# A change to a kernel

A Trainium2 kernel in raw Bass. Each change is traced through the code before it is run; then its result is given, and at the end why.

## The inputs

From the reference program:

~~~python
kernel_name = 'mk_prb_d1_jaxref_r4_b799e8'
~~~

The reference program's inputs, by name, type and shape:

~~~text
L0_attn_x: float32 [16, 1024, 256]
L0_attn_Wq: float32 [256, 256]
L0_attn_bq: float32 [256]
L0_attn_Wk: float32 [256, 256]
L0_attn_bk: float32 [256]
L0_attn_Wv: float32 [256, 256]
L0_attn_bv: float32 [256]
L0_attn_Wo: float32 [256, 256]
L0_attn_bo: float32 [256]
L0_attn_token_positions: int32 [512]
L0_ffn_W_fc: float32 [1024, 256]
L0_ffn_W_proj: float32 [256, 1024]
~~~

## The kernel

This version passes the check below. Parts that the changes do not touch are left out, as marked.

~~~python
from contextlib import ExitStack
import numpy as np
import concourse.bass as bass
from concourse import mybir
F32, F32R, BF16, I32 = mybir.dt.float32, mybir.dt.float32r, mybir.dt.bfloat16, mybir.dt.int32
ALU, ACT, AX = mybir.AluOpType, mybir.ActivationFunctionType, mybir.AxisListType
P = 128
B, S, D = 16, 1024, 256
H, DK, F = 16, 16, 1024
NF = DK // 2
THETA, LN_EPS, SCALE = 10000.0, 1e-5, 1.0 / DK ** 0.5
BETA, THRESHOLD, STEPS = 0.9, 1.0, 5
NT = S // P
G = 512
NG = S // G
KD = D // P
NFT = F // P
NTILE = H // 2
NQUAD = H // 4
VW = DK + 1
MASKED = -1e30
BOUND_HALF = 131 / 256
HEADROOM = 60.0 / SCALE
GAP_LIMIT = (64.0 / SCALE + HEADROOM) / (BOUND_HALF + 0.5)
UNITS = [((0, 0),), ((1, 0), (3, 0)), ((2, 0), (6, 1)), ((0, 1),), ((4, 1),), ((5, 1), (7, 1)), ((1, 1),), ((2, 1),),
         ((3, 1),)]
assert sorted(x for u in UNITS for x in u) == [(kt, g) for kt in range(NT) for g in range(NG) if (g + 1) * G > kt * P]
NU = len(UNITS)
NUNIT = NQUAD * NU
NSLOT = 2
NSTEP = NUNIT // 2
NFC = NG * NFT
HB = 4
def first_query(kt, g):
    return max(kt * P, g * G)
def width(kt, g):
    return (g + 1) * G - first_query(kt, g)
def column(n, seg):
    return sum(width(*x) for x in UNITS[n % NU][:seg])
assert all(column(n, len(UNITS[n])) == G for n in range(NU))
def diagonals(n):
    return [column(n, seg) for seg, (kt, g) in enumerate(UNITS[n % NU]) if kt // (G // P) == g]
RUNS = {2: ((0, 0), (1, 0), (1, 1), (2, 0)), 3: ((3, 0), (4, 0)), 4: ((5, 0), (5, 1), (6, 0)), 5: ((7, 0), (8, 0), (2, 1)),
        6: ((9, 0), (10, 0), (10, 1), (11, 0)), 7: ((12, 0), (13, 0)), 8: ((14, 0), (14, 1), (15, 0)),
        9: ((16, 0), (17, 0), (11, 1))}
RUN_AT = {n + h * NSTEP // 2: [(u + 2 * NU * h, seg) for u, seg in run] for h in range(2) for n, run in RUNS.items()}
WEIGHED = [x for n in sorted(RUN_AT) for x in RUN_AT[n]]
NSEG = len(WEIGHED)
assert len(set(WEIGHED)) == NSEG == NQUAD * sum(map(len, UNITS))
LAST_RUN = RUN_AT.pop(NSTEP)
BUFFER = (0, 1, 2, 3, 4, 0, 1, 3, 4, 0, 1, 2, 3, 0, 1, 0, 3, 0, 1, 0, 2, 3, 4, 0, 1, 3, 4, 0, 1, 2, 3, 0, 1, 0, 3, 1)
NPB = 1 + max(BUFFER)
BEFORE = [max(m for m in range(n - NUNIT, n) if BUFFER[m % NUNIT] == BUFFER[n]) for n in range(NUNIT)]
WEIGHED_BY = [1 + max(n for n, (m, seg) in enumerate(WEIGHED) if m == u) for u in range(NUNIT)]
GROUP_END = {}
for place, (u, seg) in enumerate(WEIGHED):
    GROUP_END[u // NU, UNITS[u % NU][seg][1]] = place + 1
GROUP_START = [0] + list(GROUP_END.values())[:-1]
assert list(GROUP_END) == [(q, g) for q in range(NQUAD) for g in range(NG)]
NUMER_AT = {n: end for n, run in RUN_AT.items() for end in GROUP_END if WEIGHED[GROUP_END[end] - 1] == run[-1]}
NUMER_AT[0] = (NQUAD - 1, NG - 1)
assert len(NUMER_AT) == NQUAD * NG
MASKS_BEFORE = [sum(bool(diagonals(m)) for m in range(n)) for n in range(NUNIT + 1)]
NMASK = MASKS_BEFORE[-1]
V_AT = {0: (0, 1)}
V_EARLY = {1: (2, 3)}
T_AT = {1: (0, 1, 2), 2: (3,)}
QK_AT = {2: ((0, 0), (0, 1)), 3: ((1, 0), (1, 1)), 4: ((2, 0), (2, 1)), 5: ((3, 0), (3, 1))}
O_AT = {3: 0, 4: 1, 5: 2, 6: 3}
NORM_AT = 7
MLP = ({10: 5}, {10: 3}, {6: 0, 7: 1, 8: 2, 9: 4, 11: 7, 12: 8, 13: 10, 14: 11, 15: 13, 16: 14},
       {8: (0,), 9: (1, 2), 10: (4,), 11: (5, 6), 12: (7,), 13: (8, 9), 14: (10,), 15: (11, 12), 16: (13,), 17: (14, 15)},
       {8: 3, 10: 6, 12: 9, 14: 12, 16: 15})
MLP_FIRST = tuple({n: x for n, x in t.items() if (max(x) if isinstance(x, tuple) else x) < NFT} for t in MLP)
MLP_FINAL = ({}, {}, {3: 8, 4: 9, 5: 10, 6: 11, 10: 14, 12: 15},
             {7: (8,), 8: (9,), 9: (10,), 11: (11,), 12: (12,), 13: (13,), 14: (14,), 15: (15,)}, {7: 12, 8: 13})
for tables, items in ((MLP, range(NFC)), (MLP_FIRST, range(NFT)), (MLP_FINAL, range(NFT, NFC))):
    assert sorted([*tables[0].values(), *tables[2].values(), *tables[4].values()]) == list(items)
    assert sorted([*tables[1].values(), *sum(tables[3].values(), ())]) == list(items)
def mlp_of(first, final):
    return MLP_FIRST if first else MLP_FINAL if final else MLP
DIVIDE_LAST, INVERT_LAST, INVERT_AT, DIVIDE_AT = 3, 1, 11, 14
LOW_QK_AT = {4: 0, 5: 1, 6: 2, 7: 3}
SUM_QK_AT = HIGH_QK_AT = {3: 0, 4: 1, 5: 2, 6: 3}
Y0_AT, Y1_AT, Y_FINAL_AT = 12, 17, 15
SPIKES_HERE = {8 + 2 * a + part: (a, part) for a in range(2) for part in range(2)}
SPIKES_FINAL = {16 + a: a for a in range(2)}
SPIKES_NEXT = {14 + 2 * a + part: (a, part) for a in range(2) for part in range(2)}
BIAS_HERE_AT, BIAS_NEXT_AT = 2, 13
STATS_AT = {10: range(0, 4), 11: range(4, 8)}
VAR_AT, ROOT_AT = 11, 12
XN_AT, XN_FIRST = {16: range(0, 4), 17: range(4, 8)}, {13: range(NT)}
def spike_thresholds():
    f = np.float32
    def count(y):
        mem, spikes = f(0), 0
        for _ in range(STEPS):
            reset = f(mem - f(THRESHOLD) > 0)
            mem = f(f(f(BETA) * mem + y) - reset * f(THRESHOLD))
            spikes += bool(mem - f(THRESHOLD) > 0)
        return spikes
    edges = []
    for n in range(1, STEPS + 1):
# ... lines 104 to 108 left out
        edges.append(float(lo))
    return edges
def layer_kernel(nc, x, wqk, bqk, wv, bv, wfc, wproj, wo, bo, tables, consts, selectors, out):
    edges = spike_thresholds()
    with ExitStack() as ctx:
        KB = 1024
        def here():
            return (nc.sbuf_base + 31) // 32 * 32
        def sb(name, shape, dt=F32):
            return ctx.enter_context(nc.sbuf_tensor(name, shape, dt))
        def over(name, shape, dt, at):
            return nc.alloc_sbuf_tensor_at(name, shape, dt, offset=at)
        probs_at = here()
        probs = [sb(f"probs{i}", [P, 4, G]) for i in range(NPB)]
# ... lines 123 to 126 left out
        h_at = [rot_at + 4 * KB * n for n in range(HB)]
        h_sq = [over(f"h_sq{i}", [P, G], F32, at) for i, at in enumerate(h_at)]
        h_hi = [over(f"h_hi{i}", [P, G], F32R, at + 2 * KB) for i, at in enumerate(h_at)]
        h_lo = [over(f"h_lo{i}", [P, G], F32R, at) for i, at in enumerate(h_at)]
        y_sb = sb("y_sb", [P, 2, G])
        xn_at = here()
# ... lines 133 to 136 left out
        k_ring = sb("k_ring", [P, 2, 2, S], F32R)
        wqk_hi, wqk_lo = sb("wqk_hi", [P, KD, 4 * P], F32R), sb("wqk_lo", [P, KD, 4 * P], F32R)
        wv_hi, wv_lo = sb("wv_hi", [P, KD, D], F32R), sb("wv_lo", [P, KD, D], F32R)
        wfc_hi, wfc_lo = sb("wfc_hi", [P, KD, F], F32R), sb("wfc_lo", [P, KD, F], F32R)
        wproj_hi, wproj_lo = sb("wproj_hi", [P, NFT, D], F32R), sb("wproj_lo", [P, NFT, D], F32R)
        wo_sb = sb("wo_sb", [P, KD, D])
        table = sb("table", [P, 2, S])
        xT_hi, xT_lo = sb("xT_hi", [P, KD, S], F32R), sb("xT_lo", [P, KD, S], F32R)
        v_sb = sb("v_sb", [P, NT, H, VW])
        attn_at = here()
        attn = sb("attn", [P, KD, S])
        numer_at = here()
        numer = [sb(f"numer{i}", [P, S]) for i in range(2)]
# ... lines 150 to 157 left out
        wqk_in, wv_in, wfc_in, wproj_in = (
            over(n, shape, F32, at) for n, shape, at in (
                ("wqk_in", [P, KD, 4 * P], numer_at), ("wv_in", [P, KD, D], recip_at),
                ("wfc_in", [P, KD, F], attn_at), ("wproj_in", [P, NFT, D], probs_at)))
        sel_in = over("sel_in", [P, 5 * H], F32, probs_at + 8 * KB)
        bv_rep = over("bv_rep", [P, KD, P], F32, probs_at + 16 * KB)
        const = sb("const", [P, 2 * P])
        ident, causal = const[:, 0:P], const[:, P:2 * P]
# ... lines 166 to 168 left out
        bqk_sb, neg_bqk = sb("bqk_sb", [P, 4]), sb("neg_bqk", [P, 4])
        bv_sb, bo_sb = sb("bv_sb", [P, KD]), sb("bo_sb", [P, D])
        stats = sb("stats", [P, NT, 6])
        mean, var, mean_gap, rstd = (sb(n, [P, NT]) for n in ("mean", "var", "mean_gap", "rstd"))
# ... lines 173 to 177 left out
        recip_dram = nc.dram_tensor("recip_dram", [KD, H // KD, S], F32, kind="Internal").ap()
        qk_dram = nc.dram_tensor("qk_dram", [B, 2, 2, 2, P, S], F32, kind="Internal").ap()
        shift_dram = nc.dram_tensor("shift_dram", [B, 2, NTILE, S], F32, kind="Internal").ap()
        acc_dram = nc.dram_tensor("acc_dram", [B, S, D], F32, kind="Internal").ap()
        pair = [ctx.enter_context(nc.psum_tensor(f"pair{i}", [P, 2, G], F32)) for i in range(4)]
        pv_bank = pair[2][:, 0, :]
        bank_a, bank_b, bank_c = pair[2][:, 1, :], pair[3][:, 0, :], pair[3][:, 1, :]
        v_bank = (bank_a, bank_b, bank_c, bank_a)
        xT_bank = (bank_b, bank_c, bank_a, bank_b)
        qk_bank = ((bank_c, bank_a), (bank_b, bank_c), (bank_b, bank_c), (bank_b, bank_c))
        o_bank = (bank_a, bank_a, bank_a, bank_b)
        end_bank = (bank_a, bank_b, bank_c, pair[0][:, 0, :])
        final_bank = (bank_b, bank_c, bank_b, bank_c)
        norm_bank, first_norm_bank = bank_c, pair[1][:, 0, :]
        fc_bank, proj_bank = bank_a, (bank_b, bank_c)
        bias_bank = pair[0][:, 0, 0:D]
        def sem(name):
            return ctx.enter_context(nc.semaphore(name))
        w_in = [sem(f"w_in_{n}") for n in ("qk", "v", "fc", "proj")]
        w_hi, w_lo = ([sem(f"w_{part}_{n}") for n in ("qk", "v", "fc", "proj")] for part in ("hi", "lo"))
        warm = sem("warm")
        consts_in, table_in, bias_in, wo_in = sem("consts_in"), sem("table_in"), sem("bias_in"), sem("wo_in")
        cleared, consts_done = sem("cleared"), sem("consts_done")
        bias_rep, bias_ps, bias_done = sem("bias_rep"), sem("bias_ps"), sem("bias_done")
        x_in = sem("x_in")
        stats_done, var_done = sem("stats_done"), sem("var_done")
        ln_step, vec_step = sem("ln_step"), sem("vec_step")
        rstd_done, xn_done = sem("rstd_done"), sem("xn_done")
        xT_ps, xT_hi_done, xT_lo_done = sem("xT_ps"), sem("xT_hi_done"), sem("xT_lo_done")
        qk_ps, rot_even, rot_done, rot_sum = sem("qk_ps"), sem("rot_even"), sem("rot_done"), sem("rot_sum")
        plane_hi, plane_lo, sq_done = sem("plane_hi"), sem("plane_lo"), sem("sq_done")
        planes_out = [sem("planes_out0"), sem("planes_out1")]
        ring_in = [sem("ring_in0"), sem("ring_in1")]
        v_ps, v_copied = sem("v_ps"), sem("v_copied")
        wo_ps, out_done = sem("wo_ps"), sem("out_done")
        fin_in = [sem(f"fin_in{n}") for n in range(4)]
        out_sent = [sem(f"out_sent{n}") for n in range(4)]
        norm_ps, bound_step, shift_used, gap_done, gap_max, flag_done = (
            sem(n) for n in ("norm_ps", "bound_step", "shift_used", "gap_done", "gap_max", "flag_done"))
        gap_clear, low_done, round_done = sem("gap_clear"), sem("low_done"), sem("round_done")
        shift_out = sem("shift_out")
        max_ps, max_done, max_step = sem("max_ps"), sem("max_done"), sem("max_step")
        exact_done, exact_out = sem("exact_done"), sem("exact_out")
        exact_ring = [sem("exact_ring0"), sem("exact_ring1")]
        fc_ps, relu_done, sq_h, h_hi_done, h_lo_done, proj_done = (
            sem(n) for n in ("fc_ps", "relu_done", "sq_h", "h_hi_done", "h_lo_done", "proj_done"))
        y_copied, spike_step, acc_done = sem("y_copied"), sem("spike_step"), sem("acc_done")
        rs_in, acc_out = ([sem(f"{n}{i}") for i in range(2)] for n in ("rs_in", "acc_out"))
        rs_biased = sem("rs_biased")
        scores_ps, exp_done, mask_done, pv_done = (
            sem(n) for n in ("scores_ps", "exp_done", "mask_done", "pv_done"))
        numer_done = sem("numer_done")
        numer_in = [sem("numer_in0"), sem("numer_in1")]
        denom_in, recip_done = sem("denom_in"), sem("recip_done")
        recip_out, recip_in, attn_done = sem("recip_out"), sem("recip_in"), sem("attn_done")
        NMAX = H * NT
        QMAX = NMAX // NQUAD
        RING_DMAS = 2 * 3 * 2 + 1
        stood = sem("stood")
        def alone(eng, s, value):
            eng.wait_ge(s, value)
            eng.sem_inc(stood, 1)
        block = ctx.enter_context(nc.Block())
        def items_before(b, again):
            return (b + 1) * NFC - (0 if again else NFT)
        def halves_before(b, again):
            return (b + 1) * NG - (0 if again else 1)
        def first_item(b, first, final, again):
            return 0 if first else items_before(b, again) - (NFT if final else 0)
        def half_of(b, g, first, final, again):
            return g if first else halves_before(b, again) + g - (1 if final else 0)
        @block.sync
        def _(sp):
            def rows(t, d):
                return t[d].rearrange("(t p) d -> p t d", p=P)
            sp.dma_start(xn[:, :, :], rows(x, 0)).then_inc(x_in, 16)
            sp.dma_start(const[:, :], consts).then_inc(consts_in, 16)
            sp.dma_start(bqk_sb[:, :], bqk).then_inc(consts_in, 16)
# ... lines 256 to 263 left out
            def load_x(nb, d):
                alone(sp, norm_ps, nb + 1)
                sp.dma_start(xn[:, :, :], rows(x, d)).then_inc(x_in, 16)
            def store_planes(nb, d, u):
                g, is_k = u // 2, u % 2
                alone(sp, plane_hi, nb * 4 + u + 1)
                alone(sp, plane_lo, nb * 4 + u + 1)
                for lo, src in enumerate((planes[u % 2][:, :, :].bitcast(F32), rot_b[u % 2][:, :, :])):
                    sp.dma_start(qk_dram[d, is_k, lo, :, :, g * G:(g + 1) * G].rearrange("e p s -> p e s"), src
                                 ).then_inc(planes_out[u % 2], 16)
            def ring(d, quad, landed):
                slot, tiles = quad % 2, slice(2 * quad, 2 * quad + 2)
                for is_k, dst in enumerate((q_ring, k_ring)):
                    for part in range(3):
                        lo = int(part == (1 if is_k else 2))
                        for eo in range(2):
                            sp.dma_start(dst[2 * part + eo:P:NF, slot, :, :].bitcast(F32),
                                         qk_dram[d, is_k, lo, eo].rearrange("(r t) s -> r t s", t=NTILE)[:, tiles, :]
                                         ).then_inc(landed, 16)
                sp.dma_start(q_ring[6:P:64, slot, :, :].bitcast(F32), shift_dram[d, :, tiles, :]).then_inc(landed, 16)
            def load_ring(b, d, quad, used):
                if used is not None:
                    alone(sp, scores_ps, used)
                ring(d, quad, ring_in[quad % 2])
            def store_shift(d, landed):
                for g in range(NG):
                    sp.dma_start(shift_dram[d].rearrange("h t s -> (h t) s")[:, g * G:(g + 1) * G],
                                 shift[g * H:(g + 1) * H, :].bitcast(F32)).then_inc(landed, 16)
            def load_rs(b, d, g, used, again):
                for a in range(2):
                    if used:
                        alone(sp, acc_out[a], (b * 2 + g + again) * 16)
                    sp.dma_start(rs[a][:, :, :], rows(x, d)[:, 4 * g + 2 * a:4 * g + 2 * a + 2, :]).then_inc(rs_in[a], 16)
            def store_acc(b, d, g, a, again):
                alone(sp, acc_done, (b * 2 + g + again) * 2 + a + 1)
                sp.dma_start(rows(acc_dram, d)[:, 4 * g + 2 * a:4 * g + 2 * a + 2, :], rs[a][:, :, :]
                             ).then_inc(acc_out[a], 16)
            def load_back():
                for a in range(2):
                    alone(sp, acc_out[a], B * 2 * 16)
                    alone(sp, out_sent[2 + a], 16)
                    sp.dma_start(rs[a][:, :, :], rows(out, 0)[:, 4 + 2 * a:6 + 2 * a, :]).then_inc(rs_in[a], 16)
            def store_back():
                for a in range(2):
                    alone(sp, acc_done, B * 4 + a + 1)
                    sp.dma_start(rows(out, 0)[:, 4 + 2 * a:6 + 2 * a, :], rs[a][:, :, :]).then_inc(acc_out[a], 16)
            def load_fin(b, d, again):
                for a in range(2):
                    alone(sp, acc_out[a], (b * 2 + 2 + again) * 16)
                alone(sp, attn_done, b * KD + KD)
                for n in range(4):
                    sp.dma_start(fin[n][:, :, :], rows(acc_dram, d)[:, 2 * n:2 * n + 2, :]).then_inc(fin_in[n], 16)
            def store_out(b, d, n):
                alone(sp, out_done, b * 4 + n + 1)
                sp.dma_start(rows(out, d)[:, 2 * n:2 * n + 2, :], fin[n][:, :, :]).then_inc(out_sent[n], 16)
            def gather(b, quad, last):
                k, base = quad // 2, quad % 2 * 64
                if last and quad % 2 == 0:
                    alone(sp, wo_ps, b * 4)
                alone(sp, numer_done, (b * NQUAD + quad) * 2 + 2)
                sp.dma_start(denom[base // 2:base // 2 + 32, :], numer[quad % 2][DK:P:32, :]).then_inc(denom_in, 16)
                for i in range(4):
                    sp.dma_start(attn[base + DK * i:base + DK * (i + 1), k, :],
                                 numer[quad % 2][32 * i:32 * i + DK, :]).then_inc(numer_in[k], 16)
# ... lines 328 to 340 left out
            def exact(nb, d):
                for quad in range(1, NQUAD):
                    if quad > 1:
                        alone(sp, max_ps, d * (NMAX + 1) + (quad - 1) * QMAX)
                    ring(d, quad, exact_ring[quad % 2])
                alone(sp, exact_done, d + 1)
                store_shift(d, exact_out)
                alone(sp, exact_out, (d + 1) * NG * 16)
                ring(d, 0, exact_ring[0])
# ... lines 350 to 409 left out
            def last_output(b, d, again):
                gather(b, 3, True)
                spread_recip(b, 1, True)
                load_fin(b, d, again)
                for n in range(4):
                    store_out(b, d, n)
                for n in range(4):
                    alone(sp, out_sent[n], (b + 1) * 16)
# ... lines 418 to 428 left out
            with sp.If(loose > 0):
                with sp.Fori(B, 2 * B) as b:
                    sp.sem_inc(round_done, 1)
                    sp.dma_start(xn[:, :, :], rows(x, b - B)).then_inc(x_in, 16)
                    interval(b - 1, False, False, True, False, again=True)
                    exact(b, b - B)
# ... lines 435 to 437 left out
        def _(pool):
            def chained(ins):
                ins.then_inc(ln_step, 1)
            pool.memset(neg_half[:, :], -0.5).then_inc(warm, 1)
            pool.memset(ln_b[:, :], 1.0).then_inc(warm, 1)
# ... lines 443 to 447 left out
            LN_OPS = 5
# ... lines 449 to 462 left out
            def low_weight(n):
                hi, lo, whole = ((wfc_hi, wfc_lo, wfc_in), (wproj_hi, wproj_lo, wproj_in))[n - 2]
                pool.wait_ge(w_hi[n], 1)
                pool.tensor_tensor(lo[:, :, :], whole[:, :, :], hi[:, :, :].bitcast(F32), ALU.subtract).then_inc(w_lo[n], 1)
            def add_bias(b, g, a, again):
                pool.wait_ge(rs_in[a], (b * 2 + g + again + 1) * 16)
                for t in range(2):
                    ins = pool.tensor_tensor(rs[a][:, t, :], rs[a][:, t, :], bo_sb[:, :], ALU.add)
                ins.then_inc(rs_biased, 1)
            def sum_qk(nb, u):
                pool.wait_ge(rot_done, nb * 4 + u + 1)
                pool.tensor_tensor(rot[u % 2][:, :, :], rot[u % 2][:, :, :], rot_b[u % 2][:, :, :], ALU.add
                                   ).then_inc(rot_sum, 1)
            def widest_gap():
                alone(pool, gap_done, B)
                pool.partition_all_reduce(gap_all[:, :], gap[:, :], NG * H, bass.bass_isa.ReduceOp.max
                                          ).then_inc(gap_max, 1)
            def h_low(item, i):
                pool.wait_ge(h_hi_done, item + i + 1)
                pool.tensor_tensor(h_lo[i % HB][:, :], h_sq[i % HB][:, :], h_hi[i % HB][:, :].bitcast(F32),
                                   ALU.subtract).then_inc(h_lo_done, 1)
            def mask(b, n):
                at = diagonals(n)
                alone(pool, exp_done, (b * NUNIT + n) * 2 + 2)
                for m in at:
                    view = probs[BUFFER[n]][:, :, m:m + P]
                    ins = pool.affine_select(view, view, [[0, 4], [1, P]], ALU.is_ge, 0.0, base=0, channel_multiplier=-1)
                ins.then_inc(mask_done, 1)
            def interval(b, att, last, more, norm, first=False, final=False, again=False):
                nb = b + 1
# ... lines 493 to 537 left out
        def _(act):
            def high_xT(tb, n):
                g, k = n // 2, n % 2
                act.wait_ge(xT_ps, tb * 4 + n + 1)
                act.activation(xT_hi[:, k, g * G:(g + 1) * G], xT_bank[n], ACT.Copy).then_inc(xT_hi_done, 1)
            def high_qk(nb, u, tb):
                act.wait_ge(rot_sum, nb * 4 + u + 1)
                if u == 0:
                    act.wait_ge(xT_ps, tb * 4 + 4)
                act.activation(squares[:, u, :, :], rot[u % 2][:, :, :], ACT.Square).then_inc(sq_done, 1)
                if u >= 2:
                    act.wait_ge(planes_out[u % 2], (nb * 2 + 1) * 2 * 16)
                act.activation(planes[u % 2][:, :, :], rot[u % 2][:, :, :], ACT.Copy).then_inc(plane_hi, 1)
            def take_v(b, n):
                act.wait_ge(v_ps, b * 4 + n + 1)
                act.activation(v_sb[:, 2 * n:2 * n + 2, :, 0:DK], v_bank[n].rearrange(
                    "p (t h d) -> p t h d", t=2, d=DK), ACT.Copy).then_inc(v_copied, 1)
            def rectify(nb, item, i):
                if i < 2:
                    act.wait_ge(plane_lo, nb * 4 + 3 + i)
                elif i < HB:
                    act.wait_ge(planes_out[i % 2], (nb * 2 + 2) * 2 * 16)
                else:
                    act.wait_ge(proj_done, item + i - HB + 1)
                act.wait_ge(fc_ps, item + i + 1)
                act.activation(h_sq[i % HB][:, :], fc_bank, ACT.Relu).then_inc(relu_done, 1)
            def weigh(b, n, last):
                before = BEFORE[n]
                if last or before >= 0:
                    act.wait_ge(pv_done, (b + before // NUNIT) * NSEG + WEIGHED_BY[before % NUNIT])
                for pr in range(2):
                    m = 2 * n + pr
                    act.wait_ge(scores_ps, b * 2 * NUNIT + m + 1)
                    act.activation(probs[BUFFER[n]][:, 2 * pr:2 * pr + 2, :], pair[m % NSLOT][:, :, :],
                                   ACT.Exp, scale=SCALE).then_inc(exp_done, 1)
            def high_weight(n):
                hi, whole = ((wqk_hi, wqk_in), (wv_hi, wv_in), (wfc_hi, wfc_in), (wproj_hi, wproj_in))[n]
                act.wait_ge(w_in[n], 16)
                act.activation(hi[:, :, :], whole[:, :, :], ACT.Copy).then_inc(w_hi[n], 1)
# ... lines 577 to 623 left out
        def _(dve):
            def low_weight(n):
                hi, lo, whole = ((wqk_hi, wqk_lo, wqk_in), (wv_hi, wv_lo, wv_in))[n]
                dve.wait_ge(w_hi[n], 1)
                dve.tensor_tensor(lo[:, :, :], whole[:, :, :], hi[:, :, :].bitcast(F32), ALU.subtract).then_inc(w_lo[n], 1)
            def small_constants():
                dve.wait_ge(consts_in, 16 * 3)
                dve.tensor_copy(sel[:, :], sel_in[:, :]
                                ).then_inc(consts_done, 1)
                dve.tensor_scalar(neg_bqk[:, :], bqk_sb[:, :], -1.0, None, ALU.mult).then_inc(consts_done, 1)
                dve.memset(gap[:, :], 0.0).then_inc(gap_clear, 1)
            def replicate_bias():
                dve.wait_ge(bias_in, 16 * 2)
                for k in range(KD):
                    dve.tensor_scalar(bv_rep[:, k, :], ident, 0.0, bv_sb[:, k:k + 1], ALU.mult, ALU.add
                                      ).then_inc(bias_rep, 1)
            def whole_bias():
                dve.wait_ge(bias_ps, 1)
                dve.tensor_tensor(bo_sb[:, :], bo_sb[:, :], bias_bank, ALU.add).then_inc(bias_done, 1)
            def statistics(xb, t):
                if t == 0:
                    dve.wait_ge(x_in, xb * 16 + 16)
                dve.bn_stats(stats[:, t, :], xn[:, t, :]).then_inc(stats_done, 1)
# ... lines 647 to 659 left out
            def normalise(xb, t):
                dve.wait_ge(rstd_done, xb + 1)
                dve.tensor_scalar(xn[:, t, :], xn[:, t, :], mean[:, t:t + 1], rstd[:, t:t + 1],
                                  ALU.subtract, ALU.mult).then_inc(xn_done, 1)
            def low_xT(tb, n):
                g, k = n // 2, n % 2
                cols = slice(g * G, (g + 1) * G)
                dve.wait_ge(xT_hi_done, tb * 4 + n + 1)
                dve.tensor_tensor(xT_lo[:, k, cols], xT_bank[n], xT_hi[:, k, cols].bitcast(F32),
                                  ALU.subtract).then_inc(xT_lo_done, 1)
            def rotate(nb, u, eo, used):
                g, is_k = u // 2, u % 2
                cos, sin = (table[:, n, g * G:(g + 1) * G] for n in range(2))
# ... lines 673 to 675 left out
                bank = qk_bank[u][eo]
                dve.wait_ge(qk_ps, nb * 8 + 2 * u + eo + 1)
                if eo == 0:
                    if u < 2 and used is not None:
# ... lines 680 to 682 left out
                    dve.scalar_tensor_tensor(part[:, 0, :], bank, bias, cos, ALU.add, ALU.mult)
                    dve.scalar_tensor_tensor(part[:, 1, :], bank, bias, sin, ALU.add, ALU.mult).then_inc(rot_even, 1)
                else:
                    if u >= 2:
# ... lines 687 to 689 left out
            def low_qk(nb, u):
                dve.wait_ge(plane_hi, nb * 4 + u + 1)
                dve.tensor_tensor(rot_b[u % 2][:, :, :].bitcast(F32R), rot[u % 2][:, :, :], planes[u % 2][:, :, :].bitcast(F32), ALU.subtract
                                  ).then_inc(plane_lo, 1)
            def invert(b, k):
                dve.wait_ge(denom_in, (b * NQUAD + 2 * k + 2) * 16)
                dve.reciprocal(denom[:, :], denom[:, :]).then_inc(recip_done, 1)
            def divide(b, k):
                dve.wait_ge(numer_in[k], (b + 1) * 2 * 4 * 16)
                dve.wait_ge(recip_in, (b * KD + k + 1) * 16)
                dve.tensor_tensor(attn[:, k, :], attn[:, k, :], recip_rows[:, :], ALU.mult).then_inc(attn_done, 1)
            def finish(b, n, banks=o_bank):
                dve.wait_ge(fin_in[n], b * 16 + 16)
                dve.wait_ge(wo_ps, b * 4 + n + 1)
                dve.tensor_tensor(fin[n][:, :, :], banks[n].rearrange("p (t d) -> p t d", d=D), fin[n][:, :, :], ALU.add
                                  ).then_inc(out_done, 1)
            def bound(nb, bank):
                STEPS_HERE = 5
# ... lines 708 to 724 left out
            def raise_flag():
                dve.wait_ge(gap_max, 1)
                dve.tensor_scalar(flag[:, :], gap_all[0:1, :], GAP_LIMIT, None, ALU.is_gt).then_inc(flag_done, 1)
# ... lines 728 to 743 left out
            def activate_h(item, i):
                dve.wait_ge(relu_done, item + i + 1)
                sq, hi = h_sq[i % HB][:, :], h_hi[i % HB][:, :]
                dve.tensor_tensor(sq, sq, sq, ALU.mult).then_inc(sq_h, 1)
                dve.wait_ge(sq_h, item + i + 1)
                dve.tensor_copy(hi, sq).then_inc(h_hi_done, 1)
            def spikes(half, added, a, stages, biased=None):
                base = (half * 2 + a) * STEPS
                y = y_sb[:, a, :]
                for s in stages:
                    if s == 0:
                        dve.wait_ge(y_copied, half * 2 + a + 1)
                        dve.wait_ge(acc_done, added)
                        dve.tensor_scalar(count[:, :], y, edges[s], None, ALU.is_gt).then_inc(spike_step, 1)
# ... lines 758 to 761 left out
                    else:
# ... lines 763 to 767 left out
                        dve.scalar_tensor_tensor(
                            rs[a][:, :, :], count[:, :].rearrange("p (t d) -> p t d", d=D), 1.0 / STEPS,
                            rs[a][:, :, :], ALU.mult, ALU.add).then_inc(acc_done, 1)
            def take_y(half, last_item):
                dve.wait_ge(proj_done, last_item + 1)
                for a in range(2):
                    dve.tensor_copy(y_sb[:, a, :], proj_bank[a]).then_inc(y_copied, 1)
            def take_numer(b, quad, g, last):
                dve.wait_ge(pv_done, b * NSEG + GROUP_END[quad, g])
                if g == 0 and quad % 2 == 0 and (last or quad):
                    dve.wait_ge(numer_in[0 if quad else 1], (b * 2 + quad) * 4 * 16)
                    dve.wait_ge(denom_in, (b * NQUAD + quad) * 16)
                dve.tensor_copy(numer[quad % 2][:, g * G:(g + 1) * G], pv_bank).then_inc(numer_done, 1)
            def interval(b, att, last, more, norm, first=False, final=False, again=False, bare=False):
# ... lines 782 to 785 left out
                for n in range(NSTEP):
# ... lines 787 to 840 left out
                    if more and n == Y0_AT:
                        take_y(half_of(b, 0, first, final, again), item + NFT - 1)
                    if (more or final) and n in expand_late:
                        activate_h(item, expand_late[n])
# ... lines 845 to 849 left out
            def last_output(b):
                take_numer(b, *NUMER_AT[0], True)
                invert(b, 1)
                divide(b, 1)
                for n in range(4):
                    finish(b, n, end_bank)
# ... lines 856 to 875 left out
                with dve.Fori(B, 2 * B) as b:
                    alone(dve, round_done, b - B + 1)
                    for t in range(NT):
                        statistics(b + 1, t)
                    variance(b + 1)
                    for t in range(NT):
                        normalise(b + 1, t)
                    interval(b - 1, False, False, True, False, again=True)
                    exact(b, b - B)
                    interval(b, True, False, False, False, again=True)
                    last_output(b)
        @block.tensor
        def _(pe):
            def split_product(bank, parts):
                for n, (lhsT, rhs) in enumerate(parts):
                    ins = pe.matmul(bank, lhsT, rhs, start=n == 0, stop=n == len(parts) - 1)
                return ins
            def transpose(b, tb, n, att):
                g, k = n // KD, n % KD
                pe.wait_ge(xn_done, tb * NT + 4 * g + 4)
                if n < 3 and att:
                    pe.wait_ge(v_copied, b * 4 + n + 2)
                if n == 3:
                    pe.wait_ge(xT_lo_done, tb * 4 + 1)
                for t in range(4):
                    ins = pe.transpose(xT_bank[n][:, t * P:(t + 1) * P], xn[:, 4 * g + t, k * P:(k + 1) * P], ident)
                ins.then_inc(xT_ps, 1)
            def query_key(nb, u, eo, tb):
                g, is_k = u // 2, u % 2
                cols = slice(g * G, (g + 1) * G)
                if u == 0:
                    pe.wait_ge(xT_lo_done, tb * 4 + 2 + eo)
                elif (u, eo) == (1, 0):
                    pe.wait_ge(xT_lo_done, tb * 4 + 4)
                elif u == 1:
                    pe.wait_ge(rot_even, nb * 4 + 1)
                elif eo:
                    pe.wait_ge(rot_done, nb * 4 + u)
                else:
                    pe.wait_ge(rot_even, nb * 4 + u)
                m = slice((2 * is_k + eo) * P, (2 * is_k + eo + 1) * P)
                parts = [p for k in range(KD) for p in (
                    (wqk_hi[:, k, m], xT_hi[:, k, cols]), (wqk_lo[:, k, m], xT_hi[:, k, cols]),
                    (wqk_hi[:, k, m], xT_lo[:, k, cols]))]
                split_product(qk_bank[u][eo], parts).then_inc(qk_ps, 1)
            def values(b, n, again):
                if n == 0:
                    pe.wait_ge(relu_done, items_before(b, again))
                elif n < 3:
                    pe.wait_ge(y_copied, halves_before(b, again) * 2 + n - 2)
                else:
                    pe.wait_ge(v_copied, b * 4 + 1)
                for a in range(2):
                    t = 2 * n + a
                    cols = slice(t * P, (t + 1) * P)
                    parts = [p for k in range(KD) for p in (
                        (xT_hi[:, k, cols], wv_hi[:, k, :]), (xT_hi[:, k, cols], wv_lo[:, k, :]),
                        (xT_lo[:, k, cols], wv_hi[:, k, :]))]
                    ins = split_product(v_bank[n][:, a * D:(a + 1) * D], parts)
                ins.then_inc(v_ps, 1)
            def multiply_out(bank, b, n):
                for a in range(2):
                    t = 2 * n + a
                    ins = split_product(bank[:, a * D:(a + 1) * D],
                                        [(attn[:, k, t * P:(t + 1) * P], wo_sb[:, k, :]) for k in range(KD)])
                ins.then_inc(wo_ps, 1)
            def output(b, n, more, final):
                if n == 0:
                    pe.wait_ge(attn_done, (b + 1) * KD)
                if final:
                    if n < 2:
                        pe.wait_ge(xT_lo_done, (b + 2) * 4 + 4)
                    else:
                        pe.wait_ge(out_done, b * 4 + n - 1)
                    multiply_out(final_bank[n], b, n)
                    return
                if n == 0:
                    pe.wait_ge(rot_done, (b + 2) * 4 + 1)
                elif n < 3:
                    pe.wait_ge(out_done, b * 4 + n)
                else:
                    pe.wait_ge(rot_even, (b + 2) * 4 + 4)
                multiply_out(o_bank[n], b, n)
            def norms(nb, bank):
                pe.wait_ge(rot_done, nb * 4 + 4)
                pe.wait_ge(sq_done, nb * 4 + 4)
                for rows, w, u, first, end in (
                        (0, by_one[0], 0, True, False), (32, by_one_twice, 1, True, True), (64, by_one[1], 3, True, True),
                        (0, by_one[1], 2, False, True)):
                    for eo in range(2):
                        ins = pe.matmul(bank[rows:rows + 32, :], w, squares[:, u, eo, :], start=first and eo == 0,
                                        stop=end and eo == 1, skip_group_check=True)
                ins.then_inc(norm_ps, 1)
            def exact(nb, d):
                flat = pair[0][:, :, :].rearrange("p a q -> p (a q)")
                for m in range(NMAX):
                    h, qt = m // NT, m % NT
                    quad, tile, rows = h // 4, h // 2 % 2, slice(64 * (h % 2), 64 * (h % 2) + 64)
                    slot = quad % 2
                    if m == 0:
# ... lines 976 to 980 left out
                    for g in range(qt * P // G + 1):
                        w = min(G, (qt + 1) * P - g * G)
                        ins = pe.matmul(flat[:, g * G:g * G + w], q_ring[rows, slot, tile, qt * P:(qt + 1) * P],
                                        k_ring[rows, slot, tile, g * G:g * G + w], start=True, stop=True)
                    ins.then_inc(max_ps, 1)
                pe.wait_ge(max_done, (d + 1) * NMAX)
                for t in range(NT // NG):
                    for g in range(NG):
                        ins = pe.matmul(pair[0][0:NG * H, 0, t * P:(t + 1) * P], row_max[:, g * (NT // NG) + t, :], ident,
                                        start=g == 0, stop=g == NG - 1)
                ins.then_inc(max_ps, 1)
                alone(pe, exact_ring[0], (d + 1) * 2 * RING_DMAS * 16)
            def expand(b, nb, item, i, last, final):
                g, f = i // NFT, i % NFT
                cols, m = slice(g * G, (g + 1) * G), slice(f * P, (f + 1) * P)
                if final and i == NFT:
                    pe.wait_ge(xT_lo_done, nb * 4 + 4)
                elif i:
                    pe.wait_ge(relu_done, item + i)
                elif last:
                    pe.wait_ge(out_done, (b - 1) * 4 + 3)
                else:
                    pe.wait_ge(rot_done, nb * 4 + 1)
                parts = [p for k in range(KD) for p in (
                    (wfc_hi[:, k, m], xT_hi[:, k, cols]), (wfc_lo[:, k, m], xT_hi[:, k, cols]),
                    (wfc_hi[:, k, m], xT_lo[:, k, cols]))]
                split_product(fc_bank, parts).then_inc(fc_ps, 1)
            def contract(b, nb, item, i, last, first, final):
                g, f = i // NFT, i % NFT
                hi, lo = h_hi[i % HB], h_lo[i % HB]
                pe.wait_ge(h_lo_done, item + i + 1)
                for half in range(2):
                    if final and f == 0:
                        pe.wait_ge(out_done, (b - 1) * 4 + half + 3)
                    elif i == 0:
                        if half and first:
                            pe.wait_ge(rot_done, nb * 4 + 4)
                        elif half:
                            pe.wait_ge(shift_used, nb + 1)
                        elif last:
                            pe.wait_ge(out_done, (b - 1) * 4 + 4)
                        else:
                            pe.wait_ge(rot_even, nb * 4 + 4)
                    elif f == 0:
                        pe.wait_ge(y_copied, item // NFT * 2 + half + 1)
                    for a in range(2):
                        t = 2 * half + a
                        cols = slice(t * P, (t + 1) * P)
                        for n, (h, w) in enumerate(((hi, wproj_hi), (hi, wproj_lo), (lo, wproj_hi))):
                            ins = pe.matmul(proj_bank[half][:, a * D:(a + 1) * D], h[:, cols], w[:, f, :],
                                            start=f == 0 and n == 0 and a == 0, stop=f == NFT - 1 and n == 2,
                                            skip_group_check=True)
                ins.then_inc(proj_done, 1)
            def scores(b, n, last):
                quad = n // NU
                slot = quad % 2
                if n % NU == 0:
                    pe.wait_ge(ring_in[slot], (b * 2 + quad // 2 + 1) * RING_DMAS * 16)
                for pr in range(2):
                    m = 2 * n + pr
                    if m >= NSLOT or last:
                        pe.wait_ge(exp_done, b * 2 * NUNIT + m - NSLOT + 1)
                    for seg, (kt, g) in enumerate(UNITS[n % NU]):
                        to, q0 = column(n, seg), first_query(kt, g)
                        for half in range(2):
                            rows = slice(64 * half, 64 * half + 64)
                            ins = pe.matmul(pair[m % NSLOT][:, half, to:to + width(kt, g)],
                                            k_ring[rows, slot, pr, kt * P:(kt + 1) * P],
                                            q_ring[rows, slot, pr, q0:(g + 1) * G], start=True, stop=True)
                    ins.then_inc(scores_ps, 1)
            def weigh(b, place, last):
                n, seg = WEIGHED[place]
                quad, (kt, g) = n // NU, UNITS[n % NU][seg]
                at, q0, end = column(n, seg), first_query(kt, g), GROUP_END[quad, g]
                pe.wait_ge(exp_done, b * 2 * NUNIT + 2 * n + 2)
                if diagonals(n):
                    pe.wait_ge(mask_done, b * NMASK + MASKS_BEFORE[n + 1])
                if quad == 0:
                    pe.wait_ge(v_copied, b * 4 + kt // 2 + 1)
                if place in GROUP_START and (place or last):
                    pe.wait_ge(numer_done, b * NQUAD * NG + quad * NG + g)
                for i in range(4):
                    ins = pe.matmul(pv_bank[32 * i:32 * i + VW, q0 - g * G:G], v_sb[:, kt, 4 * quad + i, :],
                                    probs[BUFFER[n]][:, i, at:at + width(kt, g)], start=place in GROUP_START,
                                    stop=place + 1 == end, skip_group_check=True)
                ins.then_inc(pv_done, 1)
            def run(b, segments, last):
                for x in segments:
                    weigh(b, WEIGHED.index(x), last)
            def interval(b, att, last, more, norm, first=False, final=False, again=False):
                nb = b + 1
                tb = nb + again
                item = first_item(b, first, final, again)
                expand_early, contract_early, expand_at, contract_at, expand_late = mlp_of(first, final)
                for n in range(NSTEP):
                    if att:
                        scores(b, 2 * n, last)
                    if last and n == 0:
                        run(b - 1, LAST_RUN, last)
                    if att and n in RUN_AT:
                        run(b, RUN_AT[n], last)
                    for m in V_EARLY.get(n, ()) if att else ():
                        values(b, m, again)
                    if (more or final) and n in expand_early:
                        expand(b, nb, item, expand_early[n], last, final)
                    if (more or final) and n in contract_early:
                        contract(b, nb, item, contract_early[n], last, first, final)
                    if att:
                        scores(b, 2 * n + 1, last)
                    for m in V_AT.get(n, ()) if att else ():
                        values(b, m, again)
                    for m in T_AT.get(n, ()) if more or final else ():
                        transpose(b, tb, m, att)
                    for u, eo in QK_AT.get(n, ()) if more else ():
                        if first and (u, eo) == (0, 0):
                            pe.wait_ge(w_lo[0], 1)
                        query_key(nb, u, eo, tb)
                    if last and n in O_AT:
                        output(b - 1, O_AT[n], more, final)
                    if more and n == NORM_AT and not first:
                        norms(nb, norm_bank)
                    if (more or final) and n in expand_at:
                        if first and expand_at[n] == 0:
                            pe.wait_ge(w_lo[2], 1)
                        expand(b, nb, item, expand_at[n], last, final)
                    if first and n == NORM_AT + 1:
                        norms(nb, first_norm_bank)
                    for i in contract_at.get(n, ()) if more or final else ():
                        if first and i == 0:
                            pe.wait_ge(w_lo[3], 1)
                        contract(b, nb, item, i, last, first, final)
                    if (more or final) and n in expand_late:
                        expand(b, nb, item, expand_late[n], last, final)
                    if first and n == 12:
                        pe.wait_ge(wo_in, 16)
                        pe.wait_ge(bias_rep, KD)
                        split_product(bias_bank, [(bv_rep[:, k, :], wo_sb[:, k, :]) for k in range(KD)]
                                      ).then_inc(bias_ps, 1)
            def last_output(b):
                run(b, LAST_RUN, True)
                pe.wait_ge(attn_done, (b + 1) * KD)
                for n in range(4):
                    multiply_out(end_bank[n], b, n)
            pe.wait_ge(consts_in, 16 * 3)
# ... lines 1125 to 1144 left out
def rotary_tables():
    inv_freq = (np.float32(1.0) / np.float32(THETA) ** (np.arange(0, DK, 2, dtype=np.float32) / np.float32(DK))).astype(np.float32)
    angles = np.arange(S, dtype=np.float32)[None, :] * inv_freq[:, None]
    rows = np.tile(np.repeat(np.arange(NF), NTILE), 2)
    return np.stack([np.cos(angles), np.sin(angles)]).astype(np.float32)[:, rows, :]
def fixed_masks():
    i = np.arange(P)
    ident = (i[:, None] == i[None, :]).astype(np.float32)
    causal = np.where(i[None, :] <= i[:, None], 0.0, MASKED).astype(np.float32)
    head = i // 64 * NTILE + i % NTILE
    mine = (head[:, None] == np.arange(H)[None, :]).astype(np.float32)
    zero = np.zeros_like(mine)
    sel = [zero, mine, zero, mine, mine]
    return np.concatenate([ident, causal], axis=1), np.concatenate(sel, axis=1)
def kernel(**inputs):
    import concourse.bacc as _bacc
    from concourse.bass_utils import run_bass_kernel_spmd as _run
    a = {n.split("_", 1)[1]: np.ascontiguousarray(inputs[n]) for n in inputs}
    half, freq, tile = (v.ravel() for v in np.meshgrid(np.arange(2), np.arange(NF), np.arange(NTILE), indexing="ij"))
    column = (2 * tile + half) * DK + 2 * freq
    order = [column, column + 1]
    laid = {
# ... lines 1167 to 1181 left out
    for name, v in laid.items():
        v = np.ascontiguousarray(v)
        arrays[f"in_{name}"] = v
        args.append(nc.dram_tensor(f"in_{name}", v.shape, mybir.dt.from_np(v.dtype), kind="ExternalInput").ap())
    args.append(nc.dram_tensor("out", (B, S, D), F32, kind="ExternalOutput").ap())
# ... lines 1187 to 1190 left out
~~~

## The check

Each version is built for the chip and then run in the instruction-level simulator with its race detector on. The run must end, and the outputs must be finite and agree with the reference within bounds. A version can fail by a data race, a semaphore race, a deadlock, NaN or inf, wrong values, a read of memory that it has not written, or a refusal by the build. The simulator fills memory that was never written with NaN and refuses most reads of bytes that still belong to an earlier tile.

## Change 1, to the kernel above

~~~diff
--- before.py
+++ after.py
@@ -66,6 +66,7 @@
 V_EARLY = {1: (2, 3)}
 T_AT = {1: (0, 1, 2), 2: (3,)}
 QK_AT = {2: ((0, 0), (0, 1)), 3: ((1, 0), (1, 1)), 4: ((2, 0), (2, 1)), 5: ((3, 0), (3, 1))}
+QK_PAIR_AT = {n: pairs[0][0] for n, pairs in QK_AT.items()}
 O_AT = {3: 0, 4: 1, 5: 2, 6: 3}
 NORM_AT = 7
 MLP = ({10: 5}, {10: 3}, {6: 0, 7: 1, 8: 2, 9: 4, 11: 7, 12: 8, 13: 10, 14: 11, 15: 13, 16: 14},
@@ -204,6 +205,7 @@
         ln_step, vec_step = sem("ln_step"), sem("vec_step")
         rstd_done, xn_done = sem("rstd_done"), sem("xn_done")
         xT_ps, xT_hi_done, xT_lo_done = sem("xT_ps"), sem("xT_hi_done"), sem("xT_lo_done")
+        qk_turn, proj_turn = sem("qk_turn"), sem("proj_turn")
         qk_ps, rot_even, rot_done, rot_sum = sem("qk_ps"), sem("rot_even"), sem("rot_done"), sem("rot_sum")
         plane_hi, plane_lo, sq_done = sem("plane_hi"), sem("plane_lo"), sem("sq_done")
         planes_out = [sem("planes_out0"), sem("planes_out1")]
@@ -900,24 +902,33 @@
                 for t in range(4):
                     ins = pe.transpose(xT_bank[n][:, t * P:(t + 1) * P], xn[:, 4 * g + t, k * P:(k + 1) * P], ident)
                 ins.then_inc(xT_ps, 1)
-            def query_key(nb, u, eo, tb):
+            def half_rows(n):
+                return slice(n % 2 * P // 2, (n % 2 + 1) * P // 2)
+            def query_key(nb, u, tb):
                 g, is_k = u // 2, u % 2
                 cols = slice(g * G, (g + 1) * G)
                 if u == 0:
-                    pe.wait_ge(xT_lo_done, tb * 4 + 2 + eo)
-                elif (u, eo) == (1, 0):
+                    pe.wait_ge(xT_lo_done, tb * 4 + 3)
+                elif u == 1:
                     pe.wait_ge(xT_lo_done, tb * 4 + 4)
-                elif u == 1:
                     pe.wait_ge(rot_even, nb * 4 + 1)
-                elif eo:
+                else:
                     pe.wait_ge(rot_done, nb * 4 + u)
-                else:
-                    pe.wait_ge(rot_even, nb * 4 + u)
-                m = slice((2 * is_k + eo) * P, (2 * is_k + eo + 1) * P)
-                parts = [p for k in range(KD) for p in (
-                    (wqk_hi[:, k, m], xT_hi[:, k, cols]), (wqk_lo[:, k, m], xT_hi[:, k, cols]),
-                    (wqk_hi[:, k, m], xT_lo[:, k, cols]))]
-                split_product(qk_bank[u][eo], parts).then_inc(qk_ps, 1)
+                terms = [(w, x, k) for k in range(KD) for w, x in ((wqk_hi, xT_hi), (wqk_lo, xT_hi), (wqk_hi, xT_lo))]
+                for turn in range(2):
+                    if turn:
+                        pe.wait_ge(qk_turn, nb * 4 + u + 1)
+                    for n, (w, x, k) in enumerate(terms):
+                        for eo in range(2):
+                            rows = half_rows(eo + turn)
+                            m = slice((2 * is_k + eo) * P, (2 * is_k + eo + 1) * P)
+                            ins = pe.matmul(qk_bank[u][eo], w[rows, k, m], x[rows, k, cols],
+                                            start=turn == 0 and n == 0, stop=turn == 1 and n == len(terms) - 1,
+                                            skip_group_check=True)
+                            if turn and n == len(terms) - 1:
+                                ins.then_inc(qk_ps, 1)
+                    if turn == 0:
+                        ins.then_inc(qk_turn, 1)
             def values(b, n, again):
                 if n == 0:
                     pe.wait_ge(relu_done, items_before(b, again))
@@ -1023,13 +1034,19 @@
                             pe.wait_ge(rot_even, nb * 4 + 4)
                     elif f == 0:
                         pe.wait_ge(y_copied, item // NFT * 2 + half + 1)
+                for turn in range(2):
+                    if turn:
+                        pe.wait_ge(proj_turn, item + i + 1)
                     for a in range(2):
-                        t = 2 * half + a
-                        cols = slice(t * P, (t + 1) * P)
                         for n, (h, w) in enumerate(((hi, wproj_hi), (hi, wproj_lo), (lo, wproj_hi))):
-                            ins = pe.matmul(proj_bank[half][:, a * D:(a + 1) * D], h[:, cols], w[:, f, :],
-                                            start=f == 0 and n == 0 and a == 0, stop=f == NFT - 1 and n == 2,
-                                            skip_group_check=True)
+                            for half in range(2):
+                                rows = half_rows(half + turn)
+                                t = 2 * half + a
+                                ins = pe.matmul(proj_bank[half][:, a * D:(a + 1) * D], h[rows, t * P:(t + 1) * P],
+                                                w[rows, f, :], start=f == 0 and n == 0 and a == 0 and turn == 0,
+                                                stop=f == NFT - 1 and n == 2 and turn == 1, skip_group_check=True)
+                    if turn == 0:
+                        ins.then_inc(proj_turn, 1)
                 ins.then_inc(proj_done, 1)
             def scores(b, n, last):
                 quad = n // NU
@@ -1091,10 +1108,10 @@
                         values(b, m, again)
                     for m in T_AT.get(n, ()) if more or final else ():
                         transpose(b, tb, m, att)
-                    for u, eo in QK_AT.get(n, ()) if more else ():
-                        if first and (u, eo) == (0, 0):
+                    if more and n in QK_PAIR_AT:
+                        if first and QK_PAIR_AT[n] == 0:
                             pe.wait_ge(w_lo[0], 1)
-                        query_key(nb, u, eo, tb)
+                        query_key(nb, QK_PAIR_AT[n], tb)
                     if last and n in O_AT:
                         output(b - 1, O_AT[n], more, final)
                     if more and n == NORM_AT and not first:
~~~

### Trace

1. The hunks, in order.
 - `QK_PAIR_AT` is added: {2: 0, 3: 1, 4: 2, 5: 3}, from `QK_AT`.
 - Two semaphores, `qk_turn` and `proj_turn`, are added.
 - `half_rows` is added. `query_key` now does both `eo` in one call, contracts 64 partitions per matmul in two turns into `qk_bank[u][0]` and `qk_bank[u][1]`, and its waits are merged.
 - `contract` keeps its waits in the loop over `half`, then runs two turns of 64-row matmuls into `proj_bank = (bank_b, bank_c)`, with a `proj_turn` wait between turns.
 - `interval` on the tensor engine calls `query_key` once per `n`.

2. Do the slices cover the contraction? `half_rows(0)` is 0:64 and `half_rows(1)` is 64:128. In turn 0, eo 0 uses 0:64 and eo 1 uses 64:128; turn 1 swaps them. Each bank gets six terms on each half, twelve in all, which equals six full products. In `contract` each half and each `a` gets three terms per row half, and `rows` indexes both `h` and `w`. Operand legality: `scores` already runs F32R matmuls on partitions 64 to 128, and the Trainium skill's tiling section allows row starts at 0 and 64. Values are complete.

3. Accumulation flags. In `query_key`, `start=turn == 0 and n == 0` fires once per bank, and the banks (c,a), (b,c), (b,c), (b,c) are distinct inside a pair. In `contract` with f = 0, start fires at a = 0, n = 0, turn 0 for each bank. The PSUM page says this clears the bits of the whole bank on the written quadrants, so a = 1 in turn 0 overwrites and all later terms add. No second start falls in either bank between f = 0 and f = 7. The flags hold.

4. Semaphore counts. `qk_turn` gets one increment per call; the waited value is `nb * 4 + u + 1`, so nb = 0 gives 1, 2, 3, 4 and nb = 1 gives 5 to 8. `qk_ps` still gets two per call, on the last matmul of each eo, matching `nb * 8 + 2 * u + eo + 1`. `proj_turn` gets one per `contract`. The first interval runs items 0 to 7, giving values 1 to 8; at b = 0 `items_before` is 8, so the values are 9 to 24. The order of i on the tensor queue near n = 9 and 10 is 1, 2, then early 3, then 4, so it ascends. The final interval starts at `items_before - NFT` plus i = 8, with no gap. Each wait has only its own producer, on the same queue and issued before it.

5. Merged waits in `query_key`. For u = 0, `xT_lo_done` at tb*4+3 covers bank c (transpose 1) and bank a (transpose 2). For u = 1, tb*4+4 frees bank b and `rot_even` nb*4+1 frees bank c. For u = 2, `rot_done` nb*4+2 replaces `rot_even` nb*4+2 for bank b. Is the even read finished by then? The odd rotation follows the even one on the vector queue, which the Trainium skill calls strict FIFO; the passing `rotate` relies on the same thing where only its second even operation increments `rot_even`. Bank b is covered. Could u = 0 wait for ever? It needs transposes 0 to 2, issued at n = 1, and `low_xT(2)`, whose place in the vector `interval` is left out. Nothing printed puts it behind `rotate(0, 0)`.

6. Merged waits in `contract`. Both halves' waits now come before either half's matmuls. At i = 0 they name `rot_even`, `shift_used`, `rot_done` or `out_done`; at f = 0 they name `y_copied` from the preceding eight items. None of these needs a matmul of the current item, so no cycle appears.

7. Concurrency inside one turn. A 64-row matmul at rows 0:64 and one at 64:128 use different row groups and can run together. In a turn they write different banks, b and c. Within the turn each bank sees only one row tile. At the turn change bank b passes from rows 0:64 to rows 64:128, and `pe.wait_ge(proj_turn, item + i + 1)` stands between. The increment is on the last matmul of turn 0, and matmuls complete in program order, so it covers both banks. `qk_turn` does the same for `query_key`. These boundaries are closed.

8. Is the boundary between two calls closed too? For `query_key` the next call on a shared bank within an interval waits on `rot_even` or `rot_done`, which follow the previous call's `qk_ps`. That closes.

9. For `contract`, take n = 9 of the ordinary interval, `9: (1, 2)`. Item 1 ends in turn 1 with a = 1, n = 2: half 0 writes bank b from rows 64:128, and half 1 writes bank c from rows 0:64. Item 2 begins at turn 0: half 0 writes bank b from rows 0:64, half 1 writes bank c from rows 64:128. Both banks change row tile here, exactly as at a turn change. The waits at item 2's entry: f = 2 and i = 2, so no branch of the half loop applies, and only `pe.wait_ge(h_lo_done, item + i + 1)` remains.

10. Does `h_lo_done` imply that item 1's matmuls are finished? It follows `h_hi_done`, then `relu_done`, then `fc_ps` of `expand` 2, which was issued at n = 8, before contract 1. `rectify` with i = 2 waits on `planes_out`; with i >= 4 it waits on `proj_done, item + i - HB + 1`, the item four back. For item 6 in `11: (5, 6)` that is item 2, not item 5. So nothing waits for the immediately preceding `proj_done`; it goes to `take_y`, to `rectify`, to `rotate` and nowhere on this queue.

11. Does queue order suffice? The Trainium skill's PSUM page says different row tiles may not access one bank at the same time, raises `PSUM_COLLISION` or gives silent wrong sums, and leaves the synchronisation to software. Its Tile page makes the same exception: queue order suffices for tensor-engine writes except across row tiles. In-order start and completion does not forbid overlap. The old full 128-row matmuls used a single row tile, so the missing wait was harmless before. Item 2's first half-0 matmul queues behind item 1's last half-1 matmul on rows 0:64, which narrows the overlap with item 1's last half-0 matmul, but supplies no stated order of bank accesses.

12. The remaining place, `interval`: the `w_lo[0]` wait is kept for u = 0, and `output` and `expand` keep their bank-a waits on `rot_done`. Nothing further turns up.

13. Weighing: values, flags, counts and waits inside each call hold. The fault is the unguarded handover between consecutive `contract` calls, met first in the first interval at items 1 and 2 if its tables place them back to back, as `9: (1, 2)` does. The forecast is a PSUM bank conflict between row tiles. The doubt is whether the checker asks for a semaphore there or accepts in-order matmuls; if it accepts them, the numbers come out right.

Verdict before the run: it fails with a data race (chance of passing: 36 in 100).

### Result

The version failed with a data race.

~~~text
PsumBankConflict: PSUM bank conflict (core 0): PE WRITE(pair3) and the earlier PE WRITE(pair3) both use PSUM bank 6, partitions 0-31, and nothing orders them: the earlier instruction is PE instruction #197 and engine PE is only synchronized with PE instructions through #186. PSUM collision: two Tensor Engine matmuls from different row tiles (stationary operands at SBUF partitions 64 and 0, tiling mode 64x128) write the same PSUM bank quadrant (partitions 0-127 and 0-127) without ordering. The PE array runs different row tiles of one tiling mode concurrently; on trn2 this is NRT error 1004 (PSUM_COLLISION) at 4 or more fp32 columns per matmul and silently wrong sums at 1-2 columns.
Prior Instruction I-7644 :  PE Matmult out=[dt.float32@pair3_set+256:[[1024, 128], [1, 256]]] in=[dt.float32r@wproj_hi_set+131328:[[2048, 64], [1, 256]], dt.float32r@h_lo1_58_set+32896:[[512, 64], [1, 128]]] start_tensor_calc=False stop_tensor_calc=False tile_size=(64, 128) tile_position=(64, 0) 
Current Instruction I-7647 :  PE Matmult wait:S[h_lo_done]>=3 out=[dt.float32@pair3_set:[[1024, 128], [1, 256]]] in=[dt.float32r@wproj_hi_set+512:[[2048, 64], [1, 256]], dt.float32r@h_hi2_55_set:[[512, 64], [1, 128]]] start_tensor_calc=False stop_tensor_calc=False tile_size=(64, 128) tile_position=(0, 0) 
~~~

## Trying a fix

Step 9 found it. PE #197 is item 1's last half-0 matmul, stationary partition 64. The next `contract` call, behind `h_lo_done` >= 3, writes bank 6 (`bank_b`) from partition 0, while PE is synchronized only through #186, the end of item 1's turn 0.

~~~diff
--- before.py
+++ after.py
@@ -1021,4 +1021,6 @@
                 hi, lo = h_hi[i % HB], h_lo[i % HB]
                 pe.wait_ge(h_lo_done, item + i + 1)
+                if i:
+                    pe.wait_ge(proj_done, item + i)
                 for half in range(2):
                     if final and f == 0:
~~~

Before item `i`, exactly `item + i` calls of `contract` have incremented `proj_done`, each on its last matmul, so the wait covers both banks of the preceding call. Items ascend on the tensor queue, also in the final interval, so it cannot wait for a later call. For `i` of 0 the existing bank waits follow the readers of the earlier products. The remaining risk is a hidden fault in the merged waits or in left-out lines. Chance of passing: 88 in 100.

The patched version passed the check.

The run confirms that the wait ends the conflict and that no deadlock or second fault shows; it was not run on a chip. It cures the fault, keeping the two turns and alternating halves. It gives up overlap between consecutive `contract` calls. At i = 8 an ordinary interval's `y_copied` waits already order them. An `else` branch waiting on `proj_done` in the loop over `half` would also do.

## Why change 1 failed

The rule is the Trainium skill's PSUM page's: different row tiles may not write one bank quadrant together, and software must order them. In the base kernel `h[:, cols]` used all 128 partitions, a single row tile, so queue order was enough between calls. At 256 columns that page gives error 1004, so a chip would likely be harmed (not run).

The trace in hindsight. The trace's forecast was right, and step 9 decided it. Step 10 is false in "nothing waits for the immediately preceding `proj_done`": at i = 8 of an ordinary interval, where f == 0, `contract` waits on `y_copied`, which `take_y` increments after waiting on item 7's `proj_done`. For items 1 and 2 it holds. Step 6's "at f = 0 they name `y_copied`" leaves out the final interval, where item 8 waits on `out_done` instead; no cycle follows from that either. Step 5 leans on the partly left-out `rotate` and leaves u = 3 unworked; its wait is `rot_done` nb*4+3. Step 13's doubt whether in-order matmuls suffice is settled by the run: they do not. The patched version passed, which bears out the values, flags and merged waits of steps 2 to 6 as far as this check tests them.

To carry over. When a full-height matmul is split into row tiles that alternate over shared PSUM banks, check the row tile at the end of one call against the start of the next, as well as the turn changes inside a call, for a semaphore or a matching tile.
